# Two-block graph attention network with gated mixing on 3327 nodes

A Trainium2 kernel in raw Bass, and a series of changes to it. Each change is traced through the code, then its result is given.

The kernel works on 26 tiles of 128 nodes, taken as 13 pairs, and splits fp32 operands into high and low halves that PE multiplies in several passes. The first block normalises `X`, projects it, and walks 13 pairs by 13 units: Pool adds scores, DVE applies the leaky slope and the adjacency mask, ACT exponentiates and PE accumulates. The second block runs a loop of 2 layers: transposed projections go out to `whT_d` from two buffers in `FR`, come back one tile at a time, and feed row softmaxes in chunks of 512 columns. Each engine has its own program, and only semaphores order them, many with counts offset by `LEAD`. `FR`, `ROW` and the PSUM banks are reused under different names, so counts on slots also guard each reuse.

## The inputs

The reference program's inputs, by name, type and shape:

~~~text
x: float32 [3327, 256]
adj: float32 [3327, 3327]
L0_gnn_W_sa: float32 [256, 256]
L0_gnn_a_sa: float32 [1, 512]
L0_gnn_W_gcnb: float32 [256, 256]
L0_gnn_b_gcnb: float32 [256]
L0_gnn_Wa: float32 [1, 512]
L0_gnn_ba: float32 [1]
L0_gnn_Wb: float32 [1, 512]
L0_gnn_bb: float32 [1]
L1_gnn_W_stack: float32 [2, 256, 512]
~~~

## The kernel

This version passes the check below. Parts that the changes do not touch are left out, as marked.

~~~python
from contextlib import ExitStack
import concourse.bass as bass
from concourse import mybir
F32 = mybir.dt.float32
F32R = mybir.dt.float32r
U8 = mybir.dt.uint8
ALU = mybir.AluOpType
ACT = mybir.ActivationFunctionType
AX = mybir.AxisListType.X
P = 128
N = 3327
T = (N + P - 1) // P
NP = T * P
D = 256
K = D // P
PAIRS = T // 2
LAYERS = 2
SLOPE = 0.01
EPS_LN = 1e-5
EPS_DEN = 1e-5
GX = D + 2
HX = D + 4
WC = GX + HX + 2
X_PARTS = [(0, 8), (8, 16), (16, 22), (22, T)]
UNITS = T // 2
PART_J = [(0, 16), (16, T)]
C = 512
CHUNKS = (N + C - 1) // C
WIDTH = [C] * (CHUNKS - 1) + [NP - C * (CHUNKS - 1)]
REAL = [C] * (CHUNKS - 1) + [N - C * (CHUNKS - 1)]
BODY = 2 * CHUNKS
WHT_STORES = ((PAIRS + 1) // 2, PAIRS // 2)
BACK = [(0, 7), (7, PAIRS), (PAIRS, PAIRS + 7), (PAIRS + 7, T)]
LEAD = 14
def ring(slots, last=()):
    def build(steps):
        whole = (steps - len(last)) if last else steps
        return [i % slots for i in range(whole)] + list(last)
    return build
def before(slots, i):
    n = len(slots)
    j = i - 1
    while slots[j % n] != slots[i]:
        j -= 1
    return j
STAGE = ring(6, [3])(UNITS)
WORK1 = ring(5)(UNITS)
HALF1 = ring(3, [1])(UNITS)
SBANK = ring(5)(BODY)
TBANK = ring(2)(BODY)
WORK2 = ring(5)(BODY)
HALF2 = ring(3)(BODY)
ORDER = "S0 W5 T0 S1 W6 T1 S2 S3 T2 W0 S4 T3 W1 S5 T4 W2 S6 T5 W3 T6 W4".split()
ORDER0 = "S0 S1 S2 S3 T0 T1 T2 W0 S4 T3 W1 S5 T4 W2 S6 T5 W3 T6 W4".split()
EVACUATE = {0: (1,), 1: (2, 3), 2: (4,), 3: (5,), 4: (6,)}
def two_graph_blocks(nc, xt, adjt, wx, rows, wst, out):
    ctx = ExitStack()
    with ctx:
        def sb(name, shape, dt):
            return ctx.enter_context(nc.sbuf_tensor(name, shape, dt))
        def sem(name):
            return ctx.enter_context(nc.semaphore(name))
        adj8_d = nc.dram_tensor("adj8_scratch", [PAIRS, P, T, 2 * P], U8).ap()
        whT_d = nc.dram_tensor("whT_scratch", [T, P, 2 * K * P], F32).ap()
        x1_d = nc.dram_tensor("x1_scratch", [T, P, D], F32).ap()
        X = sb("X", [P, T, D], F32)
        RA = sb("RA", [P, T, 516], F32R)
        RB = sb("RB", [P, T * 516], F32R)
        G = RB[:, :].rearrange("p (t c) -> p t c", t=T)
        WsT = RB[:, 0:2 * K * NP].rearrange("p (s k n) -> p s k n", s=2, k=K)
        ROW = sb("ROW", [P, 2, NP], F32)
        SLB = ROW[:, 0, :]
        STG = ROW[:, 1, 0:6 * C].rearrange("p (s c) -> p s c", s=6)
        WRAW0 = ROW[:, 1, 0:2 * WC].rearrange("p (k c) -> p k c", k=K)
        AROW = ROW[:, 1, 2 * WC:2 * WC + 2 * D]
        WRAW1 = ROW[:, 0, 0:K * 2 * D].rearrange("p (k c) -> p k c", k=K)
        AF = sb("AF", [P, 5, C], F32)
        HN = AF[:, 4, :].rearrange("p (h c) -> p h c", h=2)
        FR = sb("FR", [P, 9, C], F32R)
        AH, AL, RR = 0, 3, 6
        HT = [FR[:, 2 * b:2 * b + 2, :].rearrange("p s (k n) -> p s k n", k=K) for b in range(2)]
        WHS = [FR[:, 4 + 2 * b:6 + 2 * b, :].rearrange("p h (s d n) -> p h s d n", s=2, d=K) for b in range(2)]
        WSL = FR[:, 8, :].rearrange("p (s k c) -> p s k c", s=2, k=K)
        A8 = sb("A8", [P, T, 2 * P], U8)
        WX = sb("WX", [P, 2, K, WC], F32R)
        PEB = sb("PEB", [P, 2, GX], F32)
        PAB = sb("PAB", [P, 2, GX], F32)
        BIAS = sb("BIAS", [P, GX], F32)
        IDN = sb("IDN", [P, P], F32)
        MV = sb("MV", [P, T, 2], F32)
        BN = sb("BN", [P, 2, 6], F32)
        LNT = sb("LNT", [P, 6, T], F32)
        RSTD, NMR = LNT[:, 4, :], LNT[:, 5, :]
        XA = sb("XA", [P, T, 2], F32)
        SR = sb("SR", [P, T], F32)
        COL = sb("COL", [P, 48], F32)
        WV = COL[:, 0:4].rearrange("p (s k) -> p s k", s=2)
        ZZ = COL[:, 4:8].rearrange("p (h c) -> p h c", h=2)
        SG = COL[:, 8:12].rearrange("p (h c) -> p h c", h=2)
        DN = COL[:, 12:14]
        CA = COL[:, 14:16]
        MX = COL[:, 16:16 + CHUNKS]
        SM = COL[:, 24:40].rearrange("p (h c) -> p h c", h=2)
        NMX = COL[:, 40:42]
        DEN = COL[:, 42:43]
        RIN = COL[:, 43:44]
        AG = COL[:, 44:48].rearrange("p (h c) -> p h c", h=2)
        PS = ctx.enter_context(nc.psum_tensor("PS", [P, 8, C], F32))
# ... lines 109 to 167 left out
        ws_mm = sem("ws_mm")
        wt_mm = sem("wt_mm")
        wh_mm = sem("wh_mm")
        wshi_done = sem("wshi_done")
        wslo_done = sem("wslo_done")
        wthi_done = sem("wthi_done")
        wtlo_done = sem("wtlo_done")
        whhi_done = sem("whhi_done")
        whlo_done = sem("whlo_done")
        whT_stored = [sem(f"whT_stored{b}") for b in range(2)]
        whT_full = [sem(f"whT_full{i}") for i in range(2)]
        adj8_full = [sem(f"adj8_full{i}") for i in range(2)]
        pad_zero = sem("pad_zero")
        sc_done = sem("sc_done")
        ev_done = sem("ev_done")
        max_done = sem("max_done")
        p_done = sem("p_done")
        t_done = sem("t_done")
        m_done = sem("m_done")
# ... lines 187 to 200 left out
        def staged(pr, u):
            return pr * (16 * stage_uses[STAGE[u]]) + 16 * (STAGE[:u].count(STAGE[u]) + 1)
        @block.sync
        def _(sp):
# ... lines 205 to 209 left out
            for i, (t0, t1) in enumerate(X_PARTS):
                sp.dma_start(X[:, t0:t1, :], xt[:, t0:t1, :]).then_inc(x_in[i], 16)
            sp.wait_ge(w_ready, 2)
            def load_unit(pr, u, first):
                b, n = before(STAGE, u), STAGE[:u].count(STAGE[u])
                if not (first and n == 0):
                    read = sp.to_reg(pr * UNITS + (LEAD + b + 1))
                    stored = sp.to_reg(pr * (16 * stage_uses[STAGE[u]]) + 16 * n)
                    sp.wait_ge(w_ready, 2)
                    sp.wait_ge(adjr_done, read)
                    sp.wait_ge(masked, read)
                    sp.wait_ge(bytes_out[STAGE[u]], stored)
                sp.dma_start(STG[:, STAGE[u], :],
                             adjt[bass.ds(pr, 1), :, 2 * u:2 * u + 2, :].rearrange("o p j i -> p (o j i)"))\
                    .then_inc(stage_full[STAGE[u]], 16)
            for u in range(UNITS):
                load_unit(0, u, True)
            with sp.Fori(1, PAIRS) as pr:
                for u in range(UNITS):
                    load_unit(pr, u, False)
            sp.wait_ge(s_done, PAIRS * UNITS)
            for i in range(6):
                sp.wait_ge(bytes_out[i], 16 * PAIRS * stage_uses[i])
            def store_whT(layer, pr, b):
                reached = sp.to_reg(layer * PAIRS + pr + (1 + LEAD))
                sp.wait_ge(w_ready, 2)
                sp.wait_ge(wtlo_done, reached)
                sp.dma_start(whT_d[bass.ds(2 * pr, 2), :, :].rearrange("t p f -> p t f"),
                             FR[:, 4 + 2 * b:6 + 2 * b, :].bitcast(F32)).then_inc(whT_stored[b], 16)
            with sp.Fori(0, LAYERS) as layer:
                reached = sp.to_reg(layer * (PAIRS * BODY) + (LEAD - CHUNKS))
                sp.wait_ge(w_ready, 2)
                sp.wait_ge(t_done, reached)
                sp.dma_start(WRAW1, wst[bass.ds(layer, 1), :, :, :].rearrange("o p k c -> p (o k) c"))\
                  .then_inc(w1_in, 16)
                with sp.Fori(0, (PAIRS - 1) // 2) as half:
                    for j in range(2):
                        store_whT(layer, half * 2 + j, j)
                store_whT(layer, PAIRS - 1, 0)
                for b in range(2):
                    reached = sp.to_reg(layer * (16 * WHT_STORES[b]) + (16 * WHT_STORES[b] + 16))
                    sp.wait_ge(w_ready, 2)
                    sp.wait_ge(whT_stored[b], reached)
                with sp.Fori(0, PAIRS) as pr:
                    for h in range(2):
                        reached = sp.to_reg(layer * (PAIRS * BODY) + pr * BODY + (LEAD + CHUNKS * (h - 1)))
                        sp.wait_ge(w_ready, 2)
                        sp.wait_ge(sc_done, reached)
                        sp.dma_start(FR[:, RR + h, :].bitcast(F32),
                                     whT_d[bass.ds(2 * pr + h, 1), :, :].rearrange("o p f -> p (o f)"))\
                          .then_inc(whT_full[h], 16)
                    for g, (j0, j1) in enumerate(PART_J):
                        reached = sp.to_reg(layer * (PAIRS * BODY) + pr * BODY
                                            + (LEAD - CHUNKS + (j1 * P + C - 1) // C))
                        sp.wait_ge(w_ready, 2)
                        sp.wait_ge(m_done, reached)
                        sp.dma_start(A8[:, j0:j1, :],
                                     adj8_d[bass.ds(pr, 1), :, j0:j1, :].rearrange("o p j i -> p (o j) i"))\
                          .then_inc(adj8_full[g], 16)
            back = ROW[:, :, :].rearrange("p h (t d) -> p (h t) d", d=D)
            for i, (t0, t1) in enumerate(BACK):
                chunks = -(-t1 * D // C) if t1 <= PAIRS else CHUNKS + -(-(t1 - PAIRS) * D // C)
                sp.wait_ge(t_done, LEAD + LAYERS * PAIRS * BODY - BODY + chunks)
                sp.dma_start(back[:, t0:t1, :], x1_d[t0:t1, :, :].rearrange("t p d -> p t d"))\
                  .then_inc(x1_back[i], 16)
            full = T - 1
            for i, (t0, t1) in enumerate(BACK):
                t1 = min(t1, full)
# ... lines 278 to 284 left out
        def _(pool):
            pool.sem_inc(alo_done, LEAD)
            nc.gpsimd.memset(IDN[:, :], 0.0).then_inc(ident0, 1)
            nc.gpsimd.memset(RA[:, :, D:D + 1].bitcast(F32), 1.0).then_inc(ones_set, 1)
            nc.gpsimd.memset(RA[:, :, D + 1:D + 2].bitcast(F32), 0.0).then_inc(ones_set, 1)
            pool.wait_ge(ident0, 1)
            nc.gpsimd.affine_select(out=IDN[:, :], in_=IDN[:, :], compare_op=ALU.not_equal, fill=1.0,
                                    base=0, pattern=[[-1, P]], channel_multiplier=1).then_inc(ident, 1)
            with pool.Fori(0, PAIRS) as pr:
                for u in range(UNITS):
                    s = WORK1[u]
                    reached = pool.to_reg(pr * UNITS + (LEAD + before(WORK1, u) + 1))
                    left = pool.to_reg(pr + (1 + LEAD))
                    pool.wait_ge(ident, 1)
                    if u == 0:
                        pool.wait_ge(slb_done, left)
                    if u == 4:
                        pool.wait_ge(tp_done, PAIRS + LEAD)
                    pool.wait_ge(h2lo_done, 2 * u + (2 + LEAD))
                    pool.wait_ge(lo_done, reached)
                    nc.gpsimd.tensor_tensor(
                        AF[:, s, :].rearrange("p (j i) -> p j i", j=2),
                        SLB[:, bass.ds(pr * 256, 256)].unsqueeze(1).broadcast_to([P, 2, 256]),
                        SR[:, 2 * u:2 * u + 2].unsqueeze(2).broadcast_to([P, 2, 256]),
                        ALU.add).then_inc(s_done, 1)
                    landed = pool.to_reg(staged(pr, u))
                    pool.wait_ge(ident, 1)
                    pool.wait_ge(stage_full[STAGE[u]], landed)
                    pool.wait_ge(ident, 1)
                    pool.dma_start(adj8_d[bass.ds(pr, 1), :, 2 * u:2 * u + 2, :].rearrange("o p j i -> p (o j i)"),
                                   STG[:, STAGE[u], :]).then_inc(bytes_out[STAGE[u]], 16)
            pool.wait_ge(lo_done, PAIRS * UNITS + LEAD)
            with pool.Fori(0, LAYERS) as layer:
                landed = pool.to_reg(layer * 16 + 16)
                pool.wait_ge(ident, 1)
                pool.wait_ge(w1_in, landed)
                nc.gpsimd.tensor_copy(WX[:, 0, :, 0:2 * D], WRAW1).then_inc(w1_hi, 1)
                pool.wait_ge(w1_hi, layer + 1)
                nc.gpsimd.tensor_tensor(WX[:, 1, :, 0:2 * D], WRAW1, WX[:, 0, :, 0:2 * D].bitcast(F32),
                                        ALU.subtract).then_inc(w1_ready, 1)
                with pool.Fori(0, PAIRS) as pr:
                    pool.wait_ge(x_ready, layer * T + pr * 2 + 2)
                    pool.wait_ge(tp1_done, layer * PAIRS + pr + LEAD)
                    reached = pool.to_reg(layer * (PAIRS * BODY) + LEAD)
                    pool.wait_ge(ident, 1)
                    pool.wait_ge(av_done, reached)
                    nc.gpsimd.tensor_copy(HN, X[:, bass.ds(2 * pr, 2), :]).then_inc(hn1_done, 1)
                with pool.Fori(0, PAIRS) as pr:
                    for c in range(BODY):
                        w = WIDTH[c % CHUNKS]
                        pool.wait_ge(ahi_done, layer * (PAIRS * BODY) + pr * BODY + (c + 1))
                        nc.gpsimd.tensor_tensor(FR[:, AL + HALF2[c], 0:w], AF[:, WORK2[c], 0:w],
                                                FR[:, AH + HALF2[c], 0:w].bitcast(F32), ALU.subtract)\
                          .then_inc(alo_done, 1)
            back = ROW[:, :, :].rearrange("p h (t d) -> p (h t) d", d=D)
            for i, (t0, t1) in enumerate(BACK[:2]):
                pool.wait_ge(x_ready, LAYERS * T + t1)
# ... lines 342 to 345 left out
        def _(act):
# ... lines 347 to 350 left out
            def normalise(pr):
                act.wait_ge(tp_done, pr + LEAD)
                for h in range(2):
                    last = nc.scalar.activation(HN[:, h, :], X[:, bass.ds(2 * pr + h, 1), :].squeeze(1),
                                                ACT.Relu, scale=RSTD[:, bass.ds(2 * pr + h, 1)],
                                                bias=NMR[:, bass.ds(2 * pr + h, 1)])
                last.then_inc(hn_done, 1)
            def transposed_high(pr, b, peeled=0):
                act.wait_ge(tp_done, pr + 1 + LEAD)
                if peeled or not isinstance(pr, int):
                    act.wait_ge(h2_mm, pr * 2 - 2 + LEAD)
                nc.scalar.activation(HT[b][:, 0, :, :], PS[:, 4, :].rearrange("p (k n) -> p k n", k=K),
                                     ACT.Copy).then_inc(hthi_done, 1)
            def outputs_high(pr):
                act.wait_ge(sl_mm, pr + 1)
                nc.scalar.activation(SLB[:, bass.ds(pr * 256, 256)], PS[:, 5, 0:256], ACT.Copy)\
                  .then_inc(slb_done, 1)
                for h in range(2):
                    act.wait_ge(g_mm, pr * 2 + (h + 1))
                    nc.scalar.activation(G[:, bass.ds(2 * pr + h, 1), 0:GX].squeeze(1),
                                         PS[:, h, 0:GX], ACT.Copy).then_inc(ghi_done, 1)
                for h in range(2):
                    act.wait_ge(h2_mm, pr * 2 + (h + 1) + LEAD)
                    nc.scalar.activation(RA[:, bass.ds(2 * pr + h, 1), 0:D].squeeze(1),
                                         PS[:, 2 + h, 0:D], ACT.Copy).then_inc(h2hi_done, 1)
# ... lines 376 to 390 left out
            def exp1(pr, u):
                q, i = u // UNITS, u % UNITS
                s = AF[:, WORK1[i], :]
                act.wait_ge(lr_done, pr * UNITS + (u + 1))
                nc.scalar.activation(s, s, ACT.Exp, scale=-1.0).then_inc(e_done, 1)
            def high1(pr, u):
                q, i = u // UNITS, u % UNITS
                free = LEAD + q * UNITS + before(HALF1, i) + 1
                act.wait_ge(mm_done, pr * UNITS + free)
                act.wait_ge(stage_full[STAGE[i]], staged(pr + q, i))
                nc.scalar.activation(FR[:, RR + HALF1[i], :], STG[:, STAGE[i], :], ACT.Copy)\
                  .then_inc(adjr_done, 1)
                act.wait_ge(masked, pr * UNITS + (LEAD + u + 1))
                nc.scalar.activation(FR[:, AH + HALF1[i], :], AF[:, WORK1[i], :], ACT.Copy).then_inc(hi_done, 1)
            def post_copy(pr):
                for h in range(2):
                    if h == 0:
                        act.wait_ge(first_done, pr + 1)
                    else:
                        act.wait_ge(mm_done, pr * UNITS + (LEAD + UNITS))
                    nc.scalar.activation(PEB[:, h, :], PS[:, h, 0:GX], ACT.Copy).then_inc(e_copied, 1)
            def post_gates(pr):
                act.wait_ge(z_ready, pr + 1)
                nc.scalar.activation(SG, ZZ, ACT.Tanh, scale=0.5).then_inc(sg_tanh, 1)
                act.wait_ge(sg_tanh, pr + 1)
                nc.scalar.activation(SG, SG, ACT.Copy, scale=0.5, bias=0.5).then_inc(sg_ready, 1)
            def post_gated(pr):
                act.wait_ge(sg_ready, pr + 1)
                for h in range(2):
                    last = nc.scalar.activation(PAB[:, h, 0:D], PAB[:, h, 0:D], ACT.Copy, scale=SG[:, h, 1:2])
                last.then_inc(gated, 1)
            def post_sigmoid(pr):
                act.wait_ge(v_ready, pr + 1)
                nc.scalar.activation(PEB[:, :, 0:D], PEB[:, :, 0:D], ACT.Tanh, scale=0.5).then_inc(v_tanh, 1)
            def post_sigmoid2(pr):
                act.wait_ge(v_tanh, pr + 1)
                nc.scalar.activation(PEB[:, :, 0:D], PEB[:, :, 0:D], ACT.Copy, scale=0.5, bias=0.5)\
                  .then_inc(th_ready, 1)
            def post_store(pr):
                act.wait_ge(x1_ready, pr + 1)
                act.dma_start(x1_d[bass.ds(2 * pr, 2), :, :].rearrange("t p d -> p t d"),
                              X[:, bass.ds(2 * pr, 2), :]).then_inc(x1_stored, 16)
            def roots(n, t0, t1):
                act.wait_ge(ln_in, n + 1)
                nc.scalar.activation(LNT[:, 1, t0:t1], LNT[:, 0, t0:t1], ACT.Sqrt).then_inc(ln_sqrt, 1)
            def normalise2(pr):
                for t in (2 * pr, 2 * pr + 1):
                    nc.scalar.activation(X[:, t, :], X[:, t, :], ACT.Relu, scale=RSTD[:, t:t + 1],
                                         bias=NMR[:, t:t + 1]).then_inc(x_ready, 1)
            def units_act(pr, post, more, final=False):
                for u in range(UNITS):
                    if u + 2 < UNITS or more:
                        exp1(pr, u + 2)
                    if post and u == 0:
                        post_copy(pr - 1)
                    if u + 1 < UNITS or more:
                        high1(pr, u + 1)
                    if post and u == 1:
                        post_gates(pr - 1)
                    if post and u == 2:
                        post_gated(pr - 1)
                    if post and u == 4:
                        post_sigmoid(pr - 1)
                    if post and u == 5:
                        post_sigmoid2(pr - 1)
                    if post and u == 7:
                        post_store(pr - 1)
                    if final and u == 7:
                        roots(1, 0, T - 2)
                    if final and u == 9:
                        act.wait_ge(ln_done, 2)
                        act.wait_ge(x1_stored, 16 * (PAIRS - 1))
                    if final and u >= 9:
                        normalise2(u - 9)
            exp1(0, 0)
            exp1(0, 1)
            outputs_high(PAIRS - 1)
            high1(0, 0)
            units_act(0, False, True)
            with act.Fori(1, PAIRS - 1) as pr:
                units_act(pr, True, True)
            units_act(PAIRS - 1, True, False, True)
            post_copy(PAIRS - 1)
            normalise2(4)
            normalise2(5)
            post_gates(PAIRS - 1)
            post_gated(PAIRS - 1)
            normalise2(6)
            normalise2(7)
            post_sigmoid(PAIRS - 1)
            normalise2(8)
            post_sigmoid2(PAIRS - 1)
            for pr in range(9, PAIRS - 1):
                normalise2(pr)
            post_store(PAIRS - 1)
            roots(2, T - 2, T)
            act.wait_ge(ln_done, 3)
            act.wait_ge(x1_stored, 16 * PAIRS)
            normalise2(PAIRS - 1)
            def transposed_high2(base, pr, b):
                act.wait_ge(tp1_done, base + (pr + 1) + LEAD)
                if not isinstance(pr, int):
                    act.wait_ge(wh_mm, base + (pr - 1) + LEAD)
                nc.scalar.activation(HT[b][:, 0, :, :], PS[:, 7, :].rearrange("p (k n) -> p k n", k=K),
                                     ACT.Copy).then_inc(hthi1_done, 1)
            def outputs_high2(base, layer, pr, b):
                act.wait_ge(ws_mm, base + (pr + 1))
                nc.scalar.activation(WsT[:, 0, :, bass.ds(pr * 256, 256)],
                                     PS[:, 0, :].rearrange("p (k n) -> p k n", k=K), ACT.Copy)\
                  .then_inc(wshi_done, 1)
                act.wait_ge(wt_mm, base + (pr + 1))
                act.wait_ge(whT_stored[b], layer * (16 * WHT_STORES[b]) + (pr - b) * 8 + 16)
                nc.scalar.activation(WHS[b][:, :, 0, :, :],
                                     PS[:, 1, :].rearrange("p (d h n) -> p h d n", d=K, h=2), ACT.Copy)\
                  .then_inc(wthi_done, 1)
                act.wait_ge(wh_mm, base + (pr + 1) + LEAD)
                nc.scalar.activation(RA[:, bass.ds(2 * pr, 2), 0:D],
                                     PS[:, 2, :].rearrange("p (h c) -> p h c", h=2), ACT.Copy)\
                  .then_inc(whhi_done, 1)
            def exps(tile, h, parts):
                if parts[0] == 0:
                    act.wait_ge(max_done, tile + 1)
                for c in parts:
                    r = ROW[:, h, c * C:c * C + REAL[c]]
                    nc.scalar.activation(r, r, ACT.Exp, bias=NMX[:, h:h + 1], accum_out=SM[:, h, c:c + 1])\
                      .then_inc(p_done, 1)
            def high2(chunks, c):
                w, s = WIDTH[c % CHUNKS], HALF2[c]
                act.wait_ge(m_done, chunks + (LEAD + c + 1))
                act.wait_ge(av_done, chunks + (LEAD + before(HALF2, c) + 1))
                nc.scalar.activation(FR[:, AH + s, 0:w], AF[:, WORK2[c], 0:w], ACT.Copy).then_inc(ahi_done, 1)
            def right_part(chunks, tile, h):
                act.wait_ge(av_done, chunks + (LEAD + CHUNKS * (h + 1)))
                act.wait_ge(rin_done, tile + (h + 1))
                nc.scalar.activation(PEB[:, h % 2, 0:D], PS[:, 7, D:2 * D], ACT.Copy, scale=RIN)\
                  .then_inc(right_done, 1)
            def steps_act(chunks, tile, first, last):
                for h in range(2):
                    for k in range(CHUNKS):
                        high2(chunks, h * CHUNKS + k)
                        if k == 0 and not (first and h == 0):
                            right_part(chunks, tile, h - 1)
                        if k >= CHUNKS - 3 and not (last and h == 1):
                            exps(tile + (h + 1), 1 - h, ((0, 1), (2, 3), (4, 5, 6))[k - (CHUNKS - 3)])
            with act.Fori(0, LAYERS) as layer:
                base = layer * PAIRS
                act.wait_ge(av_done, layer * (PAIRS * BODY) + LEAD)
                transposed_high2(base, 0, 0)
                with act.Fori(0, (PAIRS - 1) // 2) as half:
# ... lines 540 to 552 left out
        def _(dve):
# ... lines 554 to 592 left out
            def aggregate(i):
                dve.wait_ge(stat0, min(2 * i + 2, 2 * len(X_PARTS) - 1) if i else 2)
                for t in range(*X_PARTS[i]):
                    last = nc.vector.bn_aggr(MV[:, t, :], bn0[:, t, :])
                last.then_inc(stat0, 1)
            def variances(n, t0, t1):
                nc.vector.tensor_scalar(LNT[:, 0, t0:t1], MV[:, t0:t1, 1], EPS_LN, None, ALU.add)\
                  .then_inc(ln_in, 1)
            def scales(n, t0, t1):
# ... lines 602 to 604 left out
                nc.vector.reciprocal(r, sq).then_inc(ln_step, 1)
                dve.wait_ge(ln_step, step + 1)
                nc.vector.tensor_tensor(t, v, r, ALU.mult).then_inc(ln_step, 1)
                dve.wait_ge(ln_step, step + 2)
                nc.vector.tensor_tensor(t, t, sq, ALU.add).then_inc(ln_step, 1)
                dve.wait_ge(ln_step, step + 3)
                nc.vector.tensor_scalar(t, t, 0.5, None, ALU.mult).then_inc(ln_step, 1)
                dve.wait_ge(ln_step, step + 4)
                nc.vector.reciprocal(rstd, t).then_inc(ln_step, 1)
                dve.wait_ge(ln_step, step + 5)
                nc.vector.tensor_tensor(nmr, MV[:, t0:t1, 0], rstd, ALU.mult).then_inc(ln_step, 1)
                dve.wait_ge(ln_step, step + 6)
                nc.vector.tensor_scalar(nmr, nmr, -1.0, None, ALU.mult).then_inc(ln_done, 1)
            bn0 = PAB[:, :, :].rearrange("p h c -> p (h c)")[:, 0:6 * T].rearrange("p (t c) -> p t c", t=T)
# ... lines 619 to 629 left out
            def transposed_low(pr, b):
                dve.wait_ge(hthi_done, pr + 1)
                nc.vector.tensor_tensor(HT[b][:, 1, :, :], PS[:, 4, :].rearrange("p (k n) -> p k n", k=K),
                                        HT[b][:, 0, :, :].bitcast(F32), ALU.subtract).then_inc(htlo_done, 1)
            def outputs_low(pr):
                for h in range(2):
                    g = G[:, bass.ds(2 * pr + h, 1), :].squeeze(1)
                    dve.wait_ge(ghi_done, pr * 2 + (h + 1))
                    nc.vector.tensor_tensor(g[:, GX:2 * GX], PS[:, h, 0:GX], g[:, 0:GX].bitcast(F32),
                                            ALU.subtract).then_inc(glo_done, 1)
                for h in range(2):
                    ra = RA[:, bass.ds(2 * pr + h, 1), :].squeeze(1)
                    dve.wait_ge(h2hi_done, pr * 2 + (h + 1))
                    nc.vector.tensor_copy(XA[:, bass.ds(2 * pr + h, 1), :].squeeze(1), PS[:, 2 + h, D:D + 2])
                    nc.vector.tensor_copy(SR[:, bass.ds(2 * pr + h, 1)], PS[:, 2 + h, D + 2:D + 3])
                    nc.vector.tensor_tensor(ra[:, GX:GX + D], PS[:, 2 + h, 0:D], ra[:, 0:D].bitcast(F32),
                                            ALU.subtract).then_inc(h2lo_done, 1)
            transposed_low(0, 0)
            with dve.Fori(0, (PAIRS - 1) // 2) as half:
                p2 = half * 2
                for j in range(2):
                    transposed_low(p2 + (j + 1), (j + 1) % 2)
                    outputs_low(p2 + j)
            def leaky1(pr, u):
                s = AF[:, WORK1[u % UNITS], :]
                dve.wait_ge(s_done, pr * UNITS + (u + 1))
                nc.vector.scalar_tensor_tensor(s, s, SLOPE, s, ALU.mult, ALU.max).then_inc(lr_done, 1)
            def mask1(pr, u):
                q, i = u // UNITS, u % UNITS
                s = AF[:, WORK1[i], :]
                dve.wait_ge(e_done, pr * UNITS + (u + 1))
                dve.wait_ge(stage_full[STAGE[i]], staged(pr + q, i))
                nc.vector.tensor_tensor(s, s, STG[:, STAGE[i], :], ALU.mult).then_inc(masked, 1)
            def low1(pr, u):
                dve.wait_ge(hi_done, pr * UNITS + (u + 1))
                nc.vector.tensor_tensor(FR[:, AL + HALF1[u], :], AF[:, WORK1[u], :],
                                        FR[:, AH + HALF1[u], :].bitcast(F32), ALU.subtract).then_inc(lo_done, 1)
            def post_bias(pr):
                for h in range(2):
# ... lines 669 to 679 left out
            def post_mix(pr):
                dve.wait_ge(post1, pr * 3 + 1)
                nc.vector.reciprocal(DN, DN).then_inc(post1, 1)
                dve.wait_ge(post1, pr * 3 + 2)
                dve.wait_ge(sg_ready, pr + 1)
                nc.vector.tensor_tensor(CA, SG[:, :, 0], DN, ALU.mult).then_inc(post1, 1)
                dve.wait_ge(post1, pr * 3 + 3)
                dve.wait_ge(gated, pr + 1)
                for h in range(2):
                    last = nc.vector.scalar_tensor_tensor(PEB[:, h, 0:D], PEB[:, h, 0:D], CA[:, h:h + 1],
                                                          PAB[:, h, 0:D], ALU.mult, ALU.add)
                last.then_inc(v_ready, 1)
            def post_x1(pr):
                x = X[:, bass.ds(2 * pr, 2), :]
                dve.wait_ge(th_ready, pr + 1)
                nc.vector.tensor_tensor(x, PEB[:, :, 0:D], x, ALU.add).then_inc(x1_ready, 1)
                reached = dve.to_reg(pr + 1)
                dve.wait_ge(w_ready, 2)
                dve.wait_ge(x1_ready, reached)
                statistics(pr, pr)
            def units_dve(pr, post, more, final=False):
# ... lines 701 to 730 left out
            def transposed_low2(base, pr, b):
                dve.wait_ge(hthi1_done, base + (pr + 1))
                nc.vector.tensor_tensor(HT[b][:, 1, :, :], PS[:, 7, :].rearrange("p (k n) -> p k n", k=K),
                                        HT[b][:, 0, :, :].bitcast(F32), ALU.subtract).then_inc(htlo1_done, 1)
# ... lines 735 to 751 left out
            def evacuate(chunks, tile, c):
                h, k = c // CHUNKS, c % CHUNKS
                if k == 0:
                    dve.wait_ge(t_done, chunks + (LEAD + (h - 1) * CHUNKS))
                dve.wait_ge(sc_done, chunks + (LEAD + c + 1))
                nc.vector.tensor_scalar(ROW[:, h % 2, k * C:k * C + REAL[k]], PS[:, SBANK[c % BODY], 0:REAL[k]],
                                        1.0, None, ALU.mult, ALU.max, accum_out=MX[:, k:k + 1])\
                  .then_inc(ev_done, 1)
            def maximum(chunks, tile, h):
                dve.wait_ge(ev_done, chunks + (LEAD + (h + 1) * CHUNKS))
                nc.vector.reduce_max(NMX[:, h % 2:h % 2 + 1], MX, AX, negate=True).then_inc(max_done, 1)
                reached = dve.to_reg(tile + (h + 1))
                dve.wait_ge(w_ready, 2)
                dve.wait_ge(max_done, reached)
            def mask2(chunks, tile, c):
                h, k = c // CHUNKS, c % CHUNKS
                w = WIDTH[k]
                dve.wait_ge(t_done, chunks + (LEAD + c + 1))
                if h == 0 and k * (C // P) in (PART_J[0][0], PART_J[1][0]):
                    dve.wait_ge(adj8_full[int(k > 0)], (tile + 2) * 8)
                dve.wait_ge(alo_done, chunks + (LEAD + before(WORK2, c) + 1))
                j0, j1 = k * (C // P), k * (C // P) + w // P
                nc.vector.tensor_tensor(AF[:, WORK2[c], 0:w].rearrange("p (j i) -> p j i", i=P),
                                        PS[:, 5 + TBANK[c], 0:w].rearrange("p (j i) -> p j i", i=P),
                                        A8[:, j0:j1, h * P:(h + 1) * P], ALU.mult).then_inc(m_done, 1)
            def row_sum(chunks, tile, h):
                dve.wait_ge(p_done, chunks + (h + 1) * CHUNKS)
                nc.vector.reduce_sum(DEN, SM[:, h % 2, 0:CHUNKS], AX).then_inc(sum_step, 1)
                dve.wait_ge(sum_step, tile + (h + 1))
                nc.vector.reciprocal(RIN, DEN).then_inc(rin_done, 1)
            def sums_out(tile, h):
                dve.wait_ge(right_done, tile + (h + 1))
                nc.vector.scalar_tensor_tensor(PAB[:, h % 2, 0:D], PS[:, 7, 0:D], RIN, PEB[:, h % 2, 0:D],
                                               ALU.mult, ALU.add).then_inc(o_read, 1)
            def residual(tile, h, x):
                dve.wait_ge(o_read, tile + (h + 1) + LEAD)
                nc.vector.tensor_tensor(PAB[:, h % 2, 0:D], PAB[:, h % 2, 0:D], x, ALU.add).then_inc(res_done, 1)
                dve.wait_ge(res_done, tile + (h + 1))
                nc.vector.scalar_tensor_tensor(x, PAB[:, h % 2, 0:D], SLOPE, PAB[:, h % 2, 0:D], ALU.mult, ALU.max)\
                  .then_inc(x_ready, 1)
            def steps_dve(chunks, tile, pr, first, last):
                for h in range(2):
                    scores = not (last and h == 1)
# ... lines 795 to 804 left out
                                evacuate(chunks, tile, nxt + n)
                        if post and k == 0:
                            sums_out(tile, h - 1)
                        if post and k == 1:
                            residual(tile, h - 1, X[:, bass.ds(2 * pr + (h - 1), 1), :].squeeze(1))
                        if scores and k == CHUNKS - 3:
                            maximum(chunks, tile, h + 1)
            with dve.Fori(0, LAYERS) as layer:
                base = layer * PAIRS
                transposed_low2(base, 0, 0)
                with dve.Fori(0, (PAIRS - 1) // 2) as half:
                    p2 = half * 2
                    for j in range(2):
                        transposed_low2(base, p2 + (j + 1), (j + 1) % 2)
                        outputs_low2(base, p2 + j, j)
                outputs_low2(base, PAIRS - 1, 0)
                chunks0, tile0 = layer * (PAIRS * BODY), layer * T
                for k in range(CHUNKS):
                    evacuate(chunks0, tile0, k)
# ... lines 824 to 838 left out
        def _(pe):
            for s in (tp_done, h2_mm, mm_done, tp1_done, wh_mm, sc_done, t_done, av_done):
                pe.sem_inc(s, LEAD)
            def product3(out, stationary, moving, n0=None):
                passes = [(0, 0), (0, 1), (1, 0)]
                for k in range(K):
                    for i, (a, b) in enumerate(passes):
                        last = nc.tensor.matmul(out, stationary(a, k), moving(b, k),
                                                start=(k == 0 and i == 0), stop=(k == K - 1 and i == 2))
                return last
            def transpose_pair(bank):
                for k in range(K):
                    for h in range(2):
                        last = nc.tensor.transpose(PS[:, bank, (2 * k + h) * P:(2 * k + h + 1) * P],
                                                   HN[:, h, k * P:(k + 1) * P], IDN[:, :])
                return last
            def transpose0(pr):
                pe.wait_ge(hn_done, pr + 1)
                transpose_pair(4).then_inc(tp_done, 1)
            def products0(pr, b):
                pe.wait_ge(slb_done, pr + LEAD)
                product3(PS[:, 5, 0:256], lambda a, k: WSL[:, a, k, :], lambda c, k: HT[b][:, c, k, :])\
                    .then_inc(sl_mm, 1)
                for h in range(2):
                    pe.wait_ge(glo_done, pr * 2 + LEAD)
                    product3(PS[:, h, 0:GX], lambda a, k: HT[b][:, a, k, h * P:(h + 1) * P],
                             lambda c, k: WX[:, c, k, 0:GX]).then_inc(g_mm, 1)
                for h in range(2):
                    pe.wait_ge(h2lo_done, pr * 2 + LEAD)
                    product3(PS[:, 2 + h, 0:HX], lambda a, k: HT[b][:, a, k, h * P:(h + 1) * P],
                             lambda c, k: WX[:, c, k, GX:GX + HX]).then_inc(h2_mm, 1)
            pe.wait_ge(ident, 1)
            pe.wait_ge(w_ready, 2)
            transpose0(0)
            with pe.Fori(0, (PAIRS - 1) // 2) as half:
# ... lines 874 to 907 left out
            def transpose2(base, pr):
                pe.wait_ge(hn1_done, base + (pr + 1))
                transpose_pair(7).then_inc(tp1_done, 1)
# ... lines 911 to 929 left out
            def scores(chunks, tile, c):
                h, k = c // CHUNKS % 2, c % CHUNKS
                if k == 0:
                    pe.wait_ge(whT_full[h], (tile + (c // CHUNKS - h) + 2) * 8)
                pe.wait_ge(ev_done, chunks + (LEAD + c - c % BODY + before(SBANK, c % BODY) + 1))
                wht = FR[:, RR + h, :].rearrange("p (s d n) -> p s d n", s=2, d=K)
                product3(PS[:, SBANK[c % BODY], 0:WIDTH[k]], lambda a, d: wht[:, a, d, :],
                         lambda b, d: WsT[:, b, d, k * C:k * C + WIDTH[k]]).then_inc(sc_done, 1)
            def transposes(chunks, c):
                h, k = c // CHUNKS, c % CHUNKS
                pe.wait_ge(p_done, chunks + (c + 1))
                pe.wait_ge(m_done, chunks + (LEAD + before(TBANK, c) + 1))
                for b in range(WIDTH[k] // P):
                    last = nc.tensor.transpose(PS[:, 5 + TBANK[c], b * P:(b + 1) * P],
                                               ROW[:, h, k * C + b * P:k * C + (b + 1) * P], IDN[:, :])
                last.then_inc(t_done, 1)
# ... lines 946 to 950 left out
                blocks = WIDTH[k] // P
                for b in range(blocks):
                    j = k * (C // P) + b
                    hi, lo = (FR[:, r + HALF2[i], b * P:(b + 1) * P] for r in (AH, AL))
                    nc.tensor.matmul(PS[:, 7, :], hi, RA[:, j, 0:2 * D], start=(j == 0), stop=False)
                    last = nc.tensor.matmul(PS[:, 7, 0:D], lo, RA[:, j, 0:D], start=False, stop=(j == T - 1))
                last.then_inc(av_done, 1)
            def steps_pe(chunks, tile, first, last):
                for h in range(2):
                    for step in (ORDER0 if first and h == 0 else ORDER):
                        kind, k = step[0], int(step[1])
                        if kind == "S" and not (last and h == 1):
                            scores(chunks, tile, (h + 1) * CHUNKS + k)
                        if kind == "T":
                            transposes(chunks, h * CHUNKS + k)
                        if kind == "W" and k < CHUNKS - 2:
                            weigh(chunks, tile, h * CHUNKS + k)
                        if kind == "W" and k >= CHUNKS - 2 and not (first and h == 0):
                            weigh(chunks, tile, (h - 1) * CHUNKS + k)
            pe.wait_ge(pad_zero, 1)
            with pe.Fori(0, LAYERS) as layer:
                base = layer * PAIRS
                pe.wait_ge(w1_ready, layer + 1)
                pe.wait_ge(o_read, layer * T + LEAD)
                transpose2(base, 0)
# ... lines 976 to 995 left out
def kernel(x, adj, L0_gnn_W_sa, L0_gnn_a_sa, L0_gnn_W_gcnb, L0_gnn_b_gcnb, L0_gnn_Wa, L0_gnn_ba,
# ... lines 997 to 1017 left out
    args = [nc.dram_tensor(n, a.shape, mybir.dt.from_np(a.dtype), kind="ExternalInput").ap()
            for n, a in arrays.items()]
    out = nc.dram_tensor("out", (N, D), F32, kind="ExternalOutput").ap()
# ... lines 1021 to 1024 left out
~~~

## The check

Each version is built for the chip and then run in the instruction-level simulator with its race detector on. The run must end, and the outputs must be finite and agree with the reference within bounds. A version can fail by a data race (a PSUM bank conflict among them), a semaphore race, a deadlock, NaN or inf, wrong values, a read of memory that it has not written, or a refusal by the build. The simulator fills memory that was never written with NaN and refuses most reads of bytes that still belong to an earlier tile.

## Change 1, to the kernel above

~~~diff
--- before.py
+++ after.py
@@ -174,6 +174,7 @@
         wtlo_done = sem("wtlo_done")
         whhi_done = sem("whhi_done")
         whlo_done = sem("whlo_done")
+        whT_last = sem("whT_last")
         whT_stored = [sem(f"whT_stored{b}") for b in range(2)]
         whT_full = [sem(f"whT_full{i}") for i in range(2)]
         adj8_full = [sem(f"adj8_full{i}") for i in range(2)]
@@ -230,12 +231,28 @@
             sp.wait_ge(s_done, PAIRS * UNITS)
             for i in range(6):
                 sp.wait_ge(bytes_out[i], 16 * PAIRS * stage_uses[i])
-            def store_whT(layer, pr, b):
+            def load_pair(layer, pr):
+                for h in range(2):
+                    reached = sp.to_reg(layer * (PAIRS * BODY) + pr * BODY + (LEAD + CHUNKS * (h - 1)))
+                    sp.wait_ge(w_ready, 2)
+                    sp.wait_ge(sc_done, reached)
+                    sp.dma_start(FR[:, RR + h, :].bitcast(F32),
+                                 whT_d[bass.ds(2 * pr + h, 1), :, :].rearrange("o p f -> p (o f)"))\
+                      .then_inc(whT_full[h], 16)
+                for g, (j0, j1) in enumerate(PART_J):
+                    reached = sp.to_reg(layer * (PAIRS * BODY) + pr * BODY
+                                        + (LEAD - CHUNKS + (j1 * P + C - 1) // C))
+                    sp.wait_ge(w_ready, 2)
+                    sp.wait_ge(m_done, reached)
+                    sp.dma_start(A8[:, j0:j1, :],
+                                 adj8_d[bass.ds(pr, 1), :, j0:j1, :].rearrange("o p j i -> p (o j) i"))\
+                      .then_inc(adj8_full[g], 16)
+            def store_whT(layer, pr, b, stored):
                 reached = sp.to_reg(layer * PAIRS + pr + (1 + LEAD))
                 sp.wait_ge(w_ready, 2)
                 sp.wait_ge(wtlo_done, reached)
                 sp.dma_start(whT_d[bass.ds(2 * pr, 2), :, :].rearrange("t p f -> p t f"),
-                             FR[:, 4 + 2 * b:6 + 2 * b, :].bitcast(F32)).then_inc(whT_stored[b], 16)
+                             FR[:, 4 + 2 * b:6 + 2 * b, :].bitcast(F32)).then_inc(stored, 16)
             with sp.Fori(0, LAYERS) as layer:
                 reached = sp.to_reg(layer * (PAIRS * BODY) + (LEAD - CHUNKS))
                 sp.wait_ge(w_ready, 2)
@@ -244,28 +261,18 @@
                   .then_inc(w1_in, 16)
                 with sp.Fori(0, (PAIRS - 1) // 2) as half:
                     for j in range(2):
-                        store_whT(layer, half * 2 + j, j)
-                store_whT(layer, PAIRS - 1, 0)
+                        store_whT(layer, half * 2 + j, j, whT_stored[j])
+                store_whT(layer, PAIRS - 1, 0, whT_last)
                 for b in range(2):
-                    reached = sp.to_reg(layer * (16 * WHT_STORES[b]) + (16 * WHT_STORES[b] + 16))
+                    reached = sp.to_reg(layer * (8 * (PAIRS - 1)) + (8 * (PAIRS - 1) + 16))
                     sp.wait_ge(w_ready, 2)
                     sp.wait_ge(whT_stored[b], reached)
-                with sp.Fori(0, PAIRS) as pr:
-                    for h in range(2):
-                        reached = sp.to_reg(layer * (PAIRS * BODY) + pr * BODY + (LEAD + CHUNKS * (h - 1)))
-                        sp.wait_ge(w_ready, 2)
-                        sp.wait_ge(sc_done, reached)
-                        sp.dma_start(FR[:, RR + h, :].bitcast(F32),
-                                     whT_d[bass.ds(2 * pr + h, 1), :, :].rearrange("o p f -> p (o f)"))\
-                          .then_inc(whT_full[h], 16)
-                    for g, (j0, j1) in enumerate(PART_J):
-                        reached = sp.to_reg(layer * (PAIRS * BODY) + pr * BODY
-                                            + (LEAD - CHUNKS + (j1 * P + C - 1) // C))
-                        sp.wait_ge(w_ready, 2)
-                        sp.wait_ge(m_done, reached)
-                        sp.dma_start(A8[:, j0:j1, :],
-                                     adj8_d[bass.ds(pr, 1), :, j0:j1, :].rearrange("o p j i -> p (o j) i"))\
-                          .then_inc(adj8_full[g], 16)
+                load_pair(layer, 0)
+                reached = sp.to_reg(layer * 16 + 16)
+                sp.wait_ge(w_ready, 2)
+                sp.wait_ge(whT_last, reached)
+                with sp.Fori(1, PAIRS) as pr:
+                    load_pair(layer, pr)
             back = ROW[:, :, :].rearrange("p h (t d) -> p (h t) d", d=D)
             for i, (t0, t1) in enumerate(BACK):
                 chunks = -(-t1 * D // C) if t1 <= PAIRS else CHUNKS + -(-(t1 - PAIRS) * D // C)
@@ -315,13 +322,6 @@
                                    STG[:, STAGE[u], :]).then_inc(bytes_out[STAGE[u]], 16)
             pool.wait_ge(lo_done, PAIRS * UNITS + LEAD)
             with pool.Fori(0, LAYERS) as layer:
-                landed = pool.to_reg(layer * 16 + 16)
-                pool.wait_ge(ident, 1)
-                pool.wait_ge(w1_in, landed)
-                nc.gpsimd.tensor_copy(WX[:, 0, :, 0:2 * D], WRAW1).then_inc(w1_hi, 1)
-                pool.wait_ge(w1_hi, layer + 1)
-                nc.gpsimd.tensor_tensor(WX[:, 1, :, 0:2 * D], WRAW1, WX[:, 0, :, 0:2 * D].bitcast(F32),
-                                        ALU.subtract).then_inc(w1_ready, 1)
                 with pool.Fori(0, PAIRS) as pr:
                     pool.wait_ge(x_ready, layer * T + pr * 2 + 2)
                     pool.wait_ge(tp1_done, layer * PAIRS + pr + LEAD)
@@ -499,7 +499,7 @@
                                      PS[:, 0, :].rearrange("p (k n) -> p k n", k=K), ACT.Copy)\
                   .then_inc(wshi_done, 1)
                 act.wait_ge(wt_mm, base + (pr + 1))
-                act.wait_ge(whT_stored[b], layer * (16 * WHT_STORES[b]) + (pr - b) * 8 + 16)
+                act.wait_ge(whT_stored[b], layer * (8 * (PAIRS - 1)) + (pr - b) * 8 + 16)
                 nc.scalar.activation(WHS[b][:, :, 0, :, :],
                                      PS[:, 1, :].rearrange("p (d h n) -> p h d n", d=K, h=2), ACT.Copy)\
                   .then_inc(wthi_done, 1)
@@ -811,6 +811,11 @@
                             maximum(chunks, tile, h + 1)
             with dve.Fori(0, LAYERS) as layer:
                 base = layer * PAIRS
+                dve.wait_ge(w1_in, layer * 16 + 16)
+                nc.vector.tensor_copy(WX[:, 0, :, 0:2 * D], WRAW1).then_inc(w1_hi, 1)
+                dve.wait_ge(w1_hi, layer + 1)
+                nc.vector.tensor_tensor(WX[:, 1, :, 0:2 * D], WRAW1, WX[:, 0, :, 0:2 * D].bitcast(F32),
+                                        ALU.subtract).then_inc(w1_ready, 1)
                 transposed_low2(base, 0, 0)
                 with dve.Fori(0, (PAIRS - 1) // 2) as half:
                     p2 = half * 2
~~~

The change moves the split of WRAW1 into WX from Pool to DVE, gives each layer's last whT store its own semaphore whT_last, and loads pair 0 before waiting on it. Two things are to be checked: whether FR slots 4 and 5 stay unwritten by Pool's AL halves until that store has read them, and whether the new whT_stored targets equal the increments each slot receives.

The last store has b = 0 and reads `FR[:, 4 + 2 * b:6 + 2 * b, :]`, slots 4 and 5. Pool writes slot `AL + HALF2[c]`, so chunk 1 is the first to touch slot 4. It waits on `ahi_done`; ACT's `high2` waits on `m_done`; DVE's `mask2` for chunk 0 waits on `adj8_full[0]`. That increment comes from `load_pair(layer, 0)`, issued on SP's queue behind the store. Both transfers span 128 partitions and use all 16 engines. The Trainium skill's page "DMA: Bandwidth & Descriptors" states that when a later descriptor on one engine's queue completes, an earlier one has finished reading. The full 16 therefore places the store's reads before Pool's write.

`PAIRS` is 13, so the half loop makes 6 trips and adds 6 × 16 = 96 to each `whT_stored[b]` per layer. `8 * (PAIRS - 1)` is also 96, ACT's `(pr - b) * 8` is 16 per earlier store of that slot, and the offset of 16 is untouched. The seventh slot 0 store counts once per layer on `whT_last`, matching `layer * 16 + 16`. SP waits for it before it loads pairs 1 to 12, and ACT refills slot 0 in layer 1 only after its `av_done` wait for all of layer 0.

Verdict: it passes the check.

Result: the version passed the check.

## Change 2, on top of change 1

~~~diff
--- before.py
+++ after.py
@@ -29,7 +29,6 @@
 WIDTH = [C] * (CHUNKS - 1) + [NP - C * (CHUNKS - 1)]
 REAL = [C] * (CHUNKS - 1) + [N - C * (CHUNKS - 1)]
 BODY = 2 * CHUNKS
-WHT_STORES = ((PAIRS + 1) // 2, PAIRS // 2)
 BACK = [(0, 7), (7, PAIRS), (PAIRS, PAIRS + 7), (PAIRS + 7, T)]
 LEAD = 14
 def ring(slots, last=()):
@@ -51,7 +50,6 @@
 WORK2 = ring(5)(BODY)
 HALF2 = ring(3)(BODY)
 ORDER = "S0 W5 T0 S1 W6 T1 S2 S3 T2 W0 S4 T3 W1 S5 T4 W2 S6 T5 W3 T6 W4".split()
-ORDER0 = "S0 S1 S2 S3 T0 T1 T2 W0 S4 T3 W1 S5 T4 W2 S6 T5 W3 T6 W4".split()
 EVACUATE = {0: (1,), 1: (2, 3), 2: (4,), 3: (5,), 4: (6,)}
 def two_graph_blocks(nc, xt, adjt, wx, rows, wst, out):
     ctx = ExitStack()
@@ -262,12 +260,12 @@
                 with sp.Fori(0, (PAIRS - 1) // 2) as half:
                     for j in range(2):
                         store_whT(layer, half * 2 + j, j, whT_stored[j])
-                store_whT(layer, PAIRS - 1, 0, whT_last)
                 for b in range(2):
                     reached = sp.to_reg(layer * (8 * (PAIRS - 1)) + (8 * (PAIRS - 1) + 16))
                     sp.wait_ge(w_ready, 2)
                     sp.wait_ge(whT_stored[b], reached)
                 load_pair(layer, 0)
+                store_whT(layer, PAIRS - 1, 0, whT_last)
                 reached = sp.to_reg(layer * 16 + 16)
                 sp.wait_ge(w_ready, 2)
                 sp.wait_ge(whT_last, reached)
@@ -329,6 +327,9 @@
                     pool.wait_ge(ident, 1)
                     pool.wait_ge(av_done, reached)
                     nc.gpsimd.tensor_copy(HN, X[:, bass.ds(2 * pr, 2), :]).then_inc(hn1_done, 1)
+                stored = pool.to_reg(layer * 16 + 16)
+                pool.wait_ge(ident, 1)
+                pool.wait_ge(whT_last, stored)
                 with pool.Fori(0, PAIRS) as pr:
                     for c in range(BODY):
                         w = WIDTH[c % CHUNKS]
@@ -962,7 +963,7 @@
                 last.then_inc(av_done, 1)
             def steps_pe(chunks, tile, first, last):
                 for h in range(2):
-                    for step in (ORDER0 if first and h == 0 else ORDER):
+                    for step in (ORDER):
                         kind, k = step[0], int(step[1])
                         if kind == "S" and not (last and h == 1):
                             scores(chunks, tile, (h + 1) * CHUNKS + k)
~~~

The change issues each layer's last whT store after load_pair(layer, 0), makes Pool wait on whT_last before its AL writes, and uses ORDER for every half step in place of ORDER0. Two things are to be checked: whether under ORDER each wait of the first half step is met by work not queued behind it, and whether load_pair(layer, 0) touches nothing the later store still needs.

In the first half step the test `not (first and h == 0)` skips W5 and W6, so PE issues S0 T0 S1 T1 S2 S3 T2. S0 to S4 are chunks 7 to 11 and wait for `ev_done` 17 to 21, which is `LEAD` plus 3 to 7: DVE makes those seven evacuations before its steps. S5 and S6 need the evacuations of chunks 7 and 8, fed by S0 and S1. T0 and T1 need `p_done` 1 and 2, from scores 0 to 6, and `m_done` 13 and 14, within `LEAD`. T2 needs the mask of chunk 0, fed by T0. Each supplier stands ahead of its waiter.

`load_pair(layer, 0)` writes `FR` slots 6 and 7 and `A8`, and reads `whT_d` blocks 0 and 1. The later store reads slots 4 and 5 and writes blocks 24 and 25. Slots 6 and 7 are free, since SP has waited on `whT_stored[1]`. Pool's `pool.wait_ge(whT_last, stored)` precedes every AL write of its layer, and SP waits on `whT_last` before pair 12 is loaded.

Verdict: it passes the check.

Result: the version passed the check.

## Change 3, to the kernel above

~~~diff
--- before.py
+++ after.py
@@ -471,15 +471,12 @@
                 units_act(pr, True, True)
             units_act(PAIRS - 1, True, False, True)
             post_copy(PAIRS - 1)
-            normalise2(4)
             normalise2(5)
+            normalise2(6)
             post_gates(PAIRS - 1)
-            post_gated(PAIRS - 1)
-            normalise2(6)
             normalise2(7)
+            normalise2(8)
             post_sigmoid(PAIRS - 1)
-            normalise2(8)
-            post_sigmoid2(PAIRS - 1)
             for pr in range(9, PAIRS - 1):
                 normalise2(pr)
             post_store(PAIRS - 1)
@@ -650,6 +647,7 @@
                 for j in range(2):
                     transposed_low(p2 + (j + 1), (j + 1) % 2)
                     outputs_low(p2 + j)
+            outputs_low(PAIRS - 1)
             def leaky1(pr, u):
                 s = AF[:, WORK1[u % UNITS], :]
                 dve.wait_ge(s_done, pr * UNITS + (u + 1))
~~~

The change rewrites ACT's tail, dropping normalise2(4) and the last pair's post_gated and post_sigmoid2, and adds outputs_low(PAIRS - 1) on DVE before leaky1. Two things are to be checked: whether gated, th_ready and x_ready still reach every count waited for, and whether the ghi_done and h2hi_done counts that this outputs_low call awaits can arrive before DVE's first leaky1.

`units_act` calls `post_gated(pr - 1)` and `post_sigmoid2(pr - 1)` for pr 1 to 12, so `gated` and `th_ready` end at 12. For pair 12, `post_mix` and `post_x1` ask for 13. Without `normalise2(4)`, ACT normalises 12 pairs and brings `x_ready` to 24, while Pool's wait for the last pair of layer 0 is 26. These counts fall short, but they bind only at the end of the first block or later.

DVE's new call has pr = 12 and waits at `dve.wait_ge(ghi_done, pr * 2 + (h + 1))` for 25. `outputs_high` adds two per pair, so pairs 0 to 11 give 24, and the next increment belongs to ACT's `outputs_high(PAIRS - 1)`. On ACT that line stands behind `exp1(0, 0)`, which waits for `lr_done` to reach 1. Only `leaky1` on DVE raises `lr_done`, and its first call lies behind the new `outputs_low(PAIRS - 1)`.

DVE waits for ACT's copy, and ACT waits for DVE's leaky step. Both stop before the first unit, so the shortfalls above are never reached.

Verdict: it deadlocks.

Result: the version deadlocked.

~~~text
DeadlockException: Deadlock detected!
simulate(): machine quiescent with 25 timeline(s) still parked — deadlock:
  core 0 I-1014: parked on SemWait { wait: SyncWait { sync_type: semaphore, id: 144, ant_name: Some("lr_done"), wait_mode: sem_ge_imm, wait_value: Some(1), wait_reg: None }, receive_overhead_ns: 8 }
  core 0 I-1016: parked on DeviceAcquire { device: Engine { engine: Activation, component: WAIT_STAGE }, role: OTHER, parts: DeviceParts { mask: 65535, mode: 0 } }
  core 0 I-1018: parked on DeviceAcquire { device: Engine { engine: Activation, component: WAIT_STAGE }, role: OTHER, parts: DeviceParts { mask: 65535, mode: 0 } }
  core 0 I-1020: parked on DeviceAcquire { device: Engine { engine: Activation, component: WAIT_STAGE }, role: OTHER, parts: DeviceParts { mask: 65535, mode: 0 } }
[cut]
~~~
